# A change to a kernel

A Trainium2 kernel in raw Bass. Each change is traced through the code before it is run; then its result is given, and at the end why.

## The inputs

The reference program's inputs, by name, type and shape:

~~~text
x: float32 [64, 64, 1024]
itok_B_3_7: int32 [64]
itok_B_4_50: int32 [64]
L0_cond_A: float32 [8, 1024, 16]
L0_cond_B: float32 [8, 16, 1024]
L0_ffn_W_base: float32 [1024, 1024]
L0_ffn_b_base: float32 [1024]
L0_ffn_lora_A: float32 [16, 8, 1024]
L0_ffn_lora_B: float32 [16, 1024, 8]
L0_ffn_router_W: float32 [16, 1024]
L0_ffn_router_b: float32 [16]
L0_ffn_domain_prior: float32 [16]
L0_ffn_active: int32 [4]
L1_cond_A: float32 [64, 1024, 16]
L1_cond_B: float32 [64, 16, 1024]
L1_ffn_W: float32 [1024, 1024]
L1_ffn_b: float32 [1024]
L1_ffn_A: float32 [4, 8, 1024]
L1_ffn_Bm: float32 [4, 1024, 8]
L1_ffn_Wr: float32 [4, 1024]
~~~

## The kernel

This version passes the check below. Parts that the changes do not touch are left out, as marked.

~~~python
from contextlib import ExitStack
import concourse.bass as bass
from concourse import mybir
F32 = mybir.dt.float32
F32R = mybir.dt.float32r
BF16 = mybir.dt.bfloat16
I32 = mybir.dt.int32
ALU = mybir.AluOpType
ACT = mybir.ActivationFunctionType
AX = mybir.AxisListType
P = 128
D = 1024
KT = D // P
# ... lines 14 to 16 left out
GROUP = 8
STEPS = SEQS // GROUP
TOK = GROUP * LEN
HALF = TOK // 2
HSEQ = GROUP // 2
HR_ = HSEQ * RANK
ADAPT0 = 8
EXP = 4
ER = 8
LR = EXP * ER
FC = EXP * (ER + 1)
HC = P + LR + 2
CH = 4
KC = KT // CH
TT = TOK // P
SLOT = KT * RANK
PACK = KT * (2 * ER + 1) + 2
# ... lines 34 to 39 stand in the diff
L0ROWS = (slice(HR_, P), slice(0, HR_))
E0ROWS = (slice(HR_, HR_ + LR), slice(0, LR))
E1ROWS = (slice(HR_ + LR, P), slice(LR, 2 * LR))
def two_layer_adapter_lora(nc, x_in, id0_row, all_ids, a0, b0_tab, ab1_tab, w0, w1, exp0, exp0_rows,
                           exp1_in, exp1_rows, bias, identity, marks, out):
    with ExitStack() as ctx:
        def sb(name, shape, dt=F32):
            return ctx.enter_context(nc.sbuf_tensor(name, shape, dt))
        def split(name, shape):
            return sb(name + "_hi", shape, F32R), sb(name + "_lo", shape, F32R)
        def sem(name):
            return ctx.enter_context(nc.semaphore(name))
        def bank(name):
            return ctx.enter_context(nc.psum_tensor(name, [P, 512], F32))
        xraw = [sb(f"xraw{i}", [P, KT, TOK]) for i in range(2)]
        slots = [t[:, KC * i:KC * (i + 1), :].rearrange("p k t -> p (k t)") for t in xraw for i in range(CH)]
        xs = split("xs", [P, KT, HALF])
        abraw = sb("abraw", [P, GROUP, 2, SLOT])
# ... lines 58 to 64 stand in the diff
        k1 = split("k1", [P, TOK])
        k2 = split("k2", [P, TOK])
        c0s = split("c0s", [P, TOK])
        cm = sb("cm", [P, TOK])
        sel = sb("sel", [P, 2, P], F32R)
        hsb = sb("hsb", [P, 2, P])
# ... lines 71 to 79 stand in the diff
        ex = sb("ex", [P, TT, EXP])
        rs = sb("rs", [P, 2, TT])
        ident = sb("ident", [P, P])
        mark = sb("mark", [P, HALF + P], BF16)
        mask = mark[:, 0:HALF].rearrange("p (a t) -> p a t", a=1).to_broadcast([P, 2, HALF])
        adapter_of = mark[:, HALF:]
        idi = sb("idi", [P, 2, STEPS], I32)
        idf = sb("idf", [P, 2, STEPS])
        ids = sb("ids", [1, 2 * SEQS + EXP], I32)
        cb = sb("cb", [P, 2, EXP])
# ... lines 90 to 97 stand in the diff
        exp0_raw = lp[:, 0:EXP * PACK].rearrange("p (e n) -> p e n", e=EXP)
        exp0_zl = exp0_raw[:, :, 0:KT * (ER + 1)].rearrange("p e (k c) -> p e k c", k=KT)
        exp0_cols = exp0_raw[:, :, KT * (ER + 1):PACK - 2].rearrange("p e (k r) -> p e k r", k=KT)
# ... lines 101 to 112 stand in the diff
        w1_in = [sem(f"w1_in{i}") for i in range(WRING)]
        x_in_sem = [sem(f"x_in{i}") for i in range(CH)]
        gathered = sem("gathered")
        stored = [sem(f"stored{i}") for i in range(CH)]
# ... lines 117 to 124 stand in the diff
            sem(n) for n in ("f0_done", "f0_hi", "f0_lo", "bias_step", "ln_done"))
        x_hi, x_lo, x_lo_dve, x_used = (sem(n) for n in ("x_hi", "x_lo", "x_lo_dve", "x_used"))
        b_hi, b_lo, a_hi, a_lo = (sem(n) for n in ("b_hi", "b_lo", "a_hi", "a_lo"))
        cm_done, c0_hi, c0_lo, sel_built, sel_done = (
# ... lines 129 to 140 stand in the diff
            body(0, 0, False)
            with eng.Fori(0, (STEPS - 1 - apart) // 2) as turn:
                for u in range(2):
                    body(2 * turn + (u + 1), (u + 1) % 2, False)
            for g in range(STEPS - apart, STEPS):
                body(g, g % 2, g == STEPS - 1)
        def b_quarter(tensor, q):
            return tensor[:, :, q, :].rearrange("p k (b r) -> p b k r", b=HSEQ)
        def b_raw(q):
            seqs = slice(0, HSEQ) if q >= 2 else slice(HSEQ, GROUP)
            raw = abraw[:, seqs, 0, :] if q in (1, 2) else b0raw[:, seqs, :]
            return raw.rearrange("p b (k r) -> p b k r", k=KT)
        a_raw = abraw[:, :, 1, :].rearrange("p b (k r) -> p b k r", k=KT)
        def after_step(eng, signal, count):
            if not (isinstance(count, int) and count == 0):
                eng.wait_ge(signal, count)
        @block.sync
        def _(sp):
            def load_x(g, par, i):
                sp.dma_start(xraw[par][:, KC * i:KC * (i + 1), :],
                             x_in[bass.ds(g, 1), :, KC * i:KC * (i + 1), :]
                             .rearrange("a p k t -> p (a k) t")).then_inc(x_in_sem[i], 16)
            def pick(g):
                return [(sp.value_load(ids[0:1, bass.ds(g * GROUP + b, 1)], min_val=0, max_val=ADAPT0 - 1),
                         sp.value_load(ids[0:1, bass.ds(g * GROUP + (SEQS + b), 1)],
                                       min_val=0, max_val=SEQS - 1)) for b in range(GROUP)]
            def gather(picks, seqs):
                for b in seqs:
                    n0, n1 = picks[b]
                    sp.dma_start(b0raw[:, b, :],
                                 b0_tab[bass.ds(n0, 1)].rearrange("a p n -> p (a n)")).then_inc(gathered, 16)
                    sp.dma_start(abraw[:, b, :, :].rearrange("p a n -> p (a n)"),
                                 ab1_tab[bass.ds(n1, 1)].rearrange("a p n -> p (a n)")).then_inc(gathered, 16)
            def expert(e):
# ... lines 175 to 214 stand in the diff
            gather(picks, range(GROUP))
            for i in range(CH):
                if i == 0:
                    sp.wait_ge(w1_lo, KT)
                if i == CH - 1:
                    sp.wait_ge(rows_lo, 2)
                load_x(1, 1, i)
            def body(g, par, last):
                ahead = not (isinstance(g, int) and g >= STEPS - 2)
                if ahead:
                    picks = pick(g + 2)
                for i in range(CH):
                    sp.wait_ge(d_out, KT * g + KC * (i + 1))
                    sp.dma_start(out[bass.ds(g, 1), :, KC * i:KC * (i + 1), :]
                                 .rearrange("a p k t -> p (a k) t"),
                                 xraw[par][:, KC * i:KC * (i + 1), :]).then_inc(stored[i], 16)
                    if ahead:
                        if i == 0:
                            sp.wait_ge(a_lo, g + 2)
                        else:
                            sp.wait_ge(stored[i - 1], 16 * g + 16)
                            load_x(g + 2, par, i - 1)
                        gather(picks, range(2 * i, 2 * i + 2))
                if ahead:
                    sp.wait_ge(stored[CH - 1], 16 * g + 16)
                    load_x(g + 2, par, CH - 1)
            steps(sp, body, 3)
            for i in range(CH):
                sp.wait_ge(stored[i], 16 * STEPS)
        @block.tensor
        def _(pe):
            def product(acc, left, right, first=True, final=True):
                (lh, ll), (rh, rl) = left, right
# ... lines 248 to 258 stand in the diff
            ALL = slice(None)
            def project(g, half):
                if half == 0:
                    pe.wait_ge(b_lo, 4 * g + 4)
                    after_step(pe, cm_done, g)
                for kc in range(CH):
                    first_step = isinstance(g, int) and g == 0
                    if half == 0 or first_step:
                        pe.wait_ge(x_lo, (CH * half if first_step else 6 * g + 2) + kc + 1)
                    elif kc % 2 == 0:
                        pe.wait_ge(x_lo, 6 * g + 6 + kc // 2 + 1)
                    else:
                        pe.wait_ge(x_lo_dve, 2 * g + (kc // 2 - 1))
                    for k in range(KC * kc, KC * (kc + 1)):
                        cols = tuple(t[:, k, 2 - 2 * half:4 - 2 * half, :].rearrange("p a n -> p (a n)")
                                     for t in bst)
                        mm = product(ps_p[:, half * HALF:(half + 1) * HALF], cols, part(xs, ALL, k, ALL),
                                     k == 0, k == KT - 1)
                    mm.then_inc(x_used, 1)
            pe.wait_ge(a0_lo, 1)
            for k in range(KT):
# ... lines 280 to 287 stand in the diff
                             k == 0, k == KT - 1)
            mm.then_inc(f0_done, 1)
            pe.wait_ge(m0_copy, 2)
            pe.wait_ge(ident_in, 16)
            for k in range(KT):
                to = ps_d[2] if k < KT // 2 else ps_t
                mm = pe.transpose(to[:, (k % 4) * P:(k % 4 + 1) * P], m0f[:, k * P:(k + 1) * P], ident[:])
            mm.then_inc(m0t_done, 1)
            project(0, 0)
            project(0, 1)
            pe.wait_ge(m0t_lo, 2)
# ... lines 299 to 308 stand in the diff
                after_step(pe, c1_done, g)
                for half in range(2):
                    cols = slice(half * HALF, (half + 1) * HALF)
                    pe.matmul(ps_s[:, cols], sel[:, half, :], c0s[0][:, cols], start=True, stop=False,
                              skip_group_check=True)
# ... lines 314 to 331 stand in the diff
                        at = j * P + (j // 2) * HR_
                        mm = pe.transpose(ps_t[:, j * P:(j + 1) * P], lp[:, at:at + P], ident[:])
                    mm.then_inc(t_done, 1)
                pe.wait_ge(a_lo, g + 1)
                after_step(pe, d_out, KT * g)
                wide(0)
                pe.wait_ge(h_copied, g + 1)
                after_step(pe, l_lo, 4 * g)
                pe.transpose(ps_t[:, 0:P], hsb[:, 0, :], ident[:])
                pe.transpose(ps_t[:, P:2 * P], hsb[:, 1, :], ident[:]).then_inc(ht_done, 1)
                pe.wait_ge(k1_lo, g + 1)
                pe.wait_ge(f0_lo, 1)
# ... lines 344 to 356 stand in the diff
                    mm = product(ps_s[:, cols], part(hls, ALL, half, ALL), part(k2, ALL, cols), False, True)
                mm.then_inc(q_done, 1)
                if not last:
                    project(g + 1, 0)
                pe.wait_ge(c1_lo, 2 * g + 2)
                pe.wait_ge(f1_lo, 2 * g + 2)
                route(1, k2, f1s)
                if not last:
                    project(g + 1, 1)
                pe.wait_ge(l_done, 2 * g + 2)
                turn()
# ... lines 368 to 374 stand in the diff
                for m in range(KT):
                    if m >= 3:
                        pe.wait_ge(d_out, KT * g + m - 2)
                        from_layer0(m)
                    for half in range(2):
                        cols = slice(half * HALF, (half + 1) * HALF)
                        mm = product(ps_d[m % 3][:, cols], part(m1x, ALL, half, slice(m * P, (m + 1) * P)),
                                     part(k2, ALL, cols), False, True)
                    mm.then_inc(d_done, 1)
            steps(pe, body)
        @block.scalar
        def _(act):
            def copy(dst, src):
                return act.activation(dst, src, ACT.Copy)
            def split_x(g, par, half, chunks=range(CH)):
                n = 2 * g + half
                for i in chunks:
                    act.wait_ge(x_in_sem[i], 16 * g + 16)
                    if not (isinstance(n, int) and n == 0):
                        act.wait_ge(x_used, CH * n + (i + 1 - CH))
                    copy(xs[0][:, KC * i:KC * (i + 1), :],
                         xraw[par][:, KC * i:KC * (i + 1), half * HALF:(half + 1) * HALF]).then_inc(x_hi, 1)
            def split_b(g):
                act.wait_ge(gathered, 16 * 2 * GROUP * (g + 1))
                for q in QUARTERS:
                    copy(b_quarter(bst[0], q), b_raw(q)).then_inc(b_hi, 1)
            def split_a(g):
                act.wait_ge(gathered, 16 * 2 * GROUP * (g + 1))
                copy(a1s[0][:].rearrange("p k (b r) -> p b k r", b=GROUP), a_raw).then_inc(a_hi, 1)
            def c0_high(g):
                act.wait_ge(cm_done, g + 1)
                copy(c0s[0][:], cm[:]).then_inc(c0_hi, 1)
            act.wait_ge(a0_in, 16)
# ... lines 408 to 445 stand in the diff
                    c0_high(0)
            act.wait_ge(rows_in, 16 * (EXP + 1))
            for half in range(2):
                copy(m1x[0][L0ROWS[half], half, :], rows_raw[L0ROWS[0], :]).then_inc(rows_hi, 1)
            def body(g, par, last):
                act.wait_ge(h_sum, 2 * g + 2)
# ... lines 452 to 469 stand in the diff
                copy(hts[0][:], ps_t[:, 0:P]).then_inc(ht_hi, 1)
                for half in range(2):
                    rows = E0ROWS[half]
                    copy(hls[0][rows, half, :], ps_t[rows, P:2 * P]).then_inc(ht_hi, 1)
                softmax_exp(0)
# ... lines 475 to 486 stand in the diff
                    copy(k2[0][L1ROWS[half], cols], cm[L1ROWS[half], cols]).then_inc(c1_hi, 1)
                if not last:
                    split_x(g + 1, 1 - par, 1)
                softmax_exp(1)
                if not last:
                    split_a(g + 1)
                coef_high(1)
                if not last:
                    c0_high(g + 1)
            steps(act, body)
        @block.vector
        def _(dve):
            def low(dst, whole, high):
                return dve.tensor_tensor(dst, whole, high.bitcast(F32), ALU.subtract)
            def masked(g):
                dve.wait_ge(x_used, 2 * CH * (g + 1))
                dve.tensor_tensor(cm[:].rearrange("p (a t) -> p a t", a=2),
                                  ps_p[:].rearrange("p (a t) -> p a t", a=2), mask, ALU.mult).then_inc(cm_done, 1)
            def select(g):
                after_step(dve, sel_done, g)
                for half in range(2):
                    dve.tensor_scalar(sel[:, half, :], adapter_of, idf[:, half, bass.ds(g, 1)], None,
                                      ALU.is_equal).then_inc(sel_built, 1)
            def c0_low(g):
                dve.wait_ge(c0_hi, g + 1)
                low(c0s[1][:], cm[:], c0s[0][:]).then_inc(c0_lo, 1)
            def split_b(g):
                for n, q in enumerate(QUARTERS):
                    dve.wait_ge(b_hi, 4 * g + n + 1)
                    low(b_quarter(bst[1], q), b_raw(q), b_quarter(bst[0], q)).then_inc(b_lo, 1)
            def split_x_odd(g, par):
                for i in (1, 3):
# ... lines 519 to 525 stand in the diff
            dve.wait_ge(a0_hi, 1)
            low(a1s[1][:].rearrange("p k n -> p (k n)"), a0raw, a1s[0][:].rearrange("p k n -> p (k n)")
# ... lines 528 to 558 stand in the diff
            dve.memset(lp[:], 0.0).then_inc(init_done, 1)
            dve.wait_ge(marks_in, 32)
# ... lines 561 to 567 stand in the diff
                    select(0)
                    c0_low(0)
            dve.wait_ge(rows_hi, 2)
            for half in range(2):
                low(m1x[1][L0ROWS[half], half, :], rows_raw[L0ROWS[0], :], m1x[0][L0ROWS[0], 0, :]
                    ).then_inc(rows_lo, 1)
            dve.wait_ge(init_done, 2)
            def body(g, par, last):
                whole = hsb[:].rearrange("p a n -> p (a n)")
                dve.wait_ge(h_done, g + 1)
                for half in range(2):
                    dve.tensor_reduce(whole[L1ROWS[half], 0:HC],
                                      ps_h[L1ROWS[1 - half], 0:2 * HC].rearrange("p (a n) -> p n a", a=2),
# ... lines 581 to 609 stand in the diff
                    dve.tensor_reduce(rs[:, 0, :], ex[:], AX.X, ALU.add).then_inc(sm_step, 1)
                    dve.wait_ge(sm_step, at + 4)
                    dve.reciprocal(rs[:, 1, :], rs[:, 0, :]).then_inc(sm_step, 1)
                    dve.wait_ge(sm_step, at + 5)
                    dve.scalar_tensor_tensor(out=lg[:], in0=ex[:], scalar=2.0,
                                             in1=rs[:, 1, :].rearrange("p (j a) -> p j a", a=1)
                                             .to_broadcast([P, TT, EXP]),
                                             op0=ALU.mult, op1=ALU.mult).then_inc(alpha_done, 1)
# ... lines 618 to 624 stand in the diff
                dve.wait_ge(ht_hi, 3 * g + 3)
                low(hts[1][:], ps_t[:, 0:P], hts[0][:])
                for half in range(2):
                    rows = E0ROWS[half]
                    ins = low(hls[1][rows, half, :], ps_t[rows, P:2 * P], hls[0][rows, half, :])
                ins.then_inc(ht_lo, 1)
# ... lines 631 to 644 stand in the diff
                                         op0=ALU.add, op1=ALU.mult).then_inc(qm_done, 1)
                dve.wait_ge(qm_done, g + 1)
                dve.tensor_tensor(cm[:], cm[:], ps_s[:], ALU.add).then_inc(c1_done, 1)
                for half in range(2):
                    cols = slice(half * HALF, (half + 1) * HALF)
# ... lines 650 to 656 stand in the diff
                coef_low(1)
                if not last:
                    masked(g + 1)
                for m in range(KT):
                    dve.wait_ge(d_done, KT * g + m + 1)
                    dve.scalar_tensor_tensor(out=xraw[par][:, m, :], in0=ps_d[m % 3][:],
                                             scalar=bsum[:, m:m + 1], in1=xraw[par][:, m, :],
                                             op0=ALU.add, op1=ALU.add).then_inc(d_out, 1)
                    if not last and m == 1:
                        select(g + 1)
# ... lines 667 to 670 left out
        def _(pool):
            def low(dst, whole, high):
                return pool.tensor_tensor(dst, whole, high.bitcast(F32), ALU.subtract)
            def split_x(g, par, half, chunks):
                for i in chunks:
                    pool.wait_ge(x_hi, 2 * CH * g + CH * half + i + 1)
                    low(xs[1][:, KC * i:KC * (i + 1), :],
                        xraw[par][:, KC * i:KC * (i + 1), half * HALF:(half + 1) * HALF],
                        xs[0][:, KC * i:KC * (i + 1), :]).then_inc(x_lo, 1)
            def split_a(g):
                pool.wait_ge(a_hi, g + 1)
                low(a1s[1][:].rearrange("p k (b r) -> p b k r", b=GROUP), a_raw,
                    a1s[0][:].rearrange("p k (b r) -> p b k r", b=GROUP)).then_inc(a_lo, 1)
            split_x(0, 0, 0, range(CH))
            split_a(0)
            split_x(0, 0, 1, range(CH))
            def body(g, par, last):
                if not last:
                    split_x(g + 1, 1 - par, 0, range(CH))
# ... lines 690 to 692 left out
def kernel(x, itok_B_3_7, itok_B_4_50, L0_cond_A, L0_cond_B, L0_ffn_W_base, L0_ffn_b_base, L0_ffn_lora_A,
# ... lines 694 to 708 left out
    marks = np.concatenate([
# ... lines 710 to 712 left out
    row_ids = np.repeat(id0.reshape(STEPS, 2, HSEQ).transpose(1, 2, 0), RANK, axis=1)
    none = np.full_like(row_ids[0], -1)
    named = {
        "x_in": x.reshape(STEPS, TOK, KT, P).transpose(0, 3, 2, 1),
        "id0_row": np.stack([np.concatenate([none, row_ids[0]]), np.concatenate([row_ids[1], none])], axis=1),
# ... lines 718 to 723 left out
        "w0": W0.T.reshape(KT, P, D),
        "w1": W1.T.reshape(KT, P, D),
        "exp0": np.concatenate([
            tiles(np.concatenate([EA, RW[:, None, :]], axis=1)).transpose(0, 2, 3, 1).reshape(n_exp, P, -1),
            EB.reshape(n_exp, KT, P, ER).transpose(0, 2, 1, 3).reshape(n_exp, P, -1),
            np.repeat(np.stack([Rb, prior], axis=1)[:, None, :], P, axis=1)], axis=2),
        "exp0_rows": EB.transpose(0, 2, 1),
        "exp1_in": tiles(np.concatenate([LA, WR[:, None, :]], axis=1)).transpose(2, 3, 0, 1).reshape(P, -1),
        "exp1_rows": LB.transpose(0, 2, 1).reshape(LR, D),
        "bias": tiles(np.stack([b0, b1])).transpose(1, 0, 2),
        "identity": np.eye(P, dtype=np.float32),
        "marks": marks,
# ... lines 736 to 746 left out
    return y.transpose(0, 3, 2, 1).reshape(SEQS, LEN, D)
~~~

## The check

Each version is built for the chip and then run in the instruction-level simulator with its race detector on. The run must end, and the outputs must be finite and agree with the reference within bounds. A version can fail by a data race, a semaphore race, a deadlock, NaN or inf, wrong values, a read of memory that it has not written, or a refusal by the build. The simulator fills memory that was never written with NaN and refuses most reads of bytes that still belong to an earlier tile.

## Change 1, to the kernel above

~~~diff
--- before.py
+++ after.py
@@ -34,6 +34,10 @@
 SLOTS = 2 * CH
 SPARE = SLOTS - 1
 WRING = 3
+WIDE = D + FC
+WIDE_PARTS = ((slice(0, 384), 0), (slice(768, WIDE), 1), (slice(384, 768), 2))
+F_PART = 1
+F_AT = D - 768
 QUARTERS = (2, 3, 0, 1)
 EPS = 1e-12
 L1ROWS = (slice(0, HR_), slice(HR_, P))
@@ -58,7 +62,7 @@
         b0raw = sb("b0raw", [P, GROUP, SLOT])
         bst = split("bst", [P, KT, 4, HR_])
         a1s = split("a1s", [P, KT, GROUP * RANK])
-        w1s = split("w1s", [P, KT, D])
+        w1s = split("w1s", [P, KT, WIDE])
         m0s = split("m0s", [P, D])
         hr = sb("hr", [P, KT, 2, HC], F32R)
         m1x = split("m1x", [P, 2, D])
@@ -71,9 +75,8 @@
         hb = hsb[:, 1, LR:LR + 1]
         hts = tuple(t[:, 0:P] for t in c0s)
         hls = split("hls", [P, 2, P])
-        f0s = split("f0s", [P, FC])
-        f1s = split("f1s", [P, 2, FC])
-        exp1s = sb("exp1s", [P, KT, 2, FC], F32R)
+        f0s = sb("f0s", [P, 2, FC], F32R)
+        f1s = sb("f1s", [P, 2, 2, FC], F32R)
         lp = sb("lp", [P, TT * P + HR_])
         lg = sb("lg", [P, TT, EXP])
         mx = sb("mx", [P, TT])
@@ -90,8 +93,8 @@
         bia = sb("bia", [P, 2, KT])
         bsum = sb("bsum", [P, KT])
         hr_hi, hr_lo = hr[:, :, 0, :], hr[:, :, 1, :]
-        exp1_hi, exp1_lo = exp1s[:, :, 0, :], exp1s[:, :, 1, :]
-        f1f = hsb[:, 0, 0:FC]
+        exp1_hi, exp1_lo = (w[:, :, D:WIDE] for w in w1s)
+        zs = hsb[:].rearrange("p a n -> p (a n)")[:, 0:TT * FC].rearrange("p (j e c) -> p j e c", j=TT, e=EXP)
         a0raw = m0f = rows_raw = slots[SPARE]
         w0raw = [slots[k] if k < SPARE else slots[CH - 1] for k in range(KT)]
         w1raw = [slots[CH + k % WRING] for k in range(KT)]
@@ -101,12 +104,9 @@
         exp0_routerb, exp0_prior = exp0_raw[:, :, PACK - 2], exp0_raw[:, :, PACK - 1]
         exp0s = tuple(t[:, 0:KT * FC].rearrange("p (k c) -> p k c", c=FC) for t in c0s)
         exp1_raw = cm[:, 0:KT * FC].rearrange("p (k c) -> p k c", c=FC)
-        w0s = tuple(m[:] for m in m1x)
+        w0s = tuple(w[:, :, 0:D] for w in w1s)
         ps_p, ps_s, ps_z, ps_h, ps_t = (bank(n) for n in ("ps_p", "ps_s", "ps_z", "ps_h", "ps_t"))
         ps_d = [bank(f"ps_d{i}") for i in range(3)]
-        z_of = [ps_z[:, i * TT * FC:(i + 1) * TT * FC].rearrange("p (j e c) -> p j e c", j=TT, e=EXP)
-                for i in range(2)]
-        ps_f = ps_h[:, 2 * HC:2 * HC + 2 * FC]
         ids_in, ident_in, marks_in, exp0_in, exp1_sem, rows_in, a0_in = (
             sem(n) for n in ("ids_in", "ident_in", "marks_in", "exp0_in", "exp1_in", "rows_in", "a0_in"))
         w0_in = [sem(f"w0_in{i}") for i in range(KT)]
@@ -117,8 +117,8 @@
         init_done = sem("init_done")
         a0_hi, a0_lo, small_hi, small_lo, rows_hi, rows_lo = (
             sem(n) for n in ("a0_hi", "a0_lo", "small_hi", "small_lo", "rows_hi", "rows_lo"))
-        w0_hi, w0_lo, w0_used, w1_hi, w1_lo = (
-            sem(n) for n in ("w0_hi", "w0_lo", "w0_used", "w1_hi", "w1_lo"))
+        w0_hi, w0_lo, w1_hi, w1_lo = (
+            sem(n) for n in ("w0_hi", "w0_lo", "w1_hi", "w1_lo"))
         m0_done, m0_hi, m0_copy, m0_lo, m0t_done, m0t_hi, m0t_lo = (
             sem(n) for n in ("m0_done", "m0_hi", "m0_copy", "m0_lo", "m0t_done", "m0t_hi", "m0t_lo"))
         f0_done, f0_hi, f0_lo, bias_step, ln_done = (
@@ -129,12 +129,12 @@
             sem(n) for n in ("cm_done", "c0_hi", "c0_lo", "sel_built", "sel_done"))
         k1_hi, k1_lo, h_done, h_sum, h_copied, ht_done, ht_hi, ht_lo = (
             sem(n) for n in ("k1_hi", "k1_lo", "h_done", "h_sum", "h_copied", "ht_done", "ht_hi", "ht_lo"))
-        m1_done, m1_hi, m1_lo, f1_done, f1_sum, f1_hi, f1_lo = (
-            sem(n) for n in ("m1_done", "m1_hi", "m1_lo", "f1_done", "f1_sum", "f1_hi", "f1_lo"))
+        m1_done, m1_hi, m1_lo, f1_hi, f1_lo = (
+            sem(n) for n in ("m1_done", "m1_hi", "m1_lo", "f1_hi", "f1_lo"))
         z_done, sm_step, exp_done, alpha_done, l_done, t_done, l_hi, l_lo = (
             sem(n) for n in ("z_done", "sm_step", "exp_done", "alpha_done", "l_done", "t_done", "l_hi", "l_lo"))
-        q_done, qm_done, c1_done, c1_hi, c1_lo = (
-            sem(n) for n in ("q_done", "qm_done", "c1_done", "c1_hi", "c1_lo"))
+        z_sum, q_done, qm_done, c1_done, c1_hi, c1_lo = (
+            sem(n) for n in ("z_sum", "q_done", "qm_done", "c1_done", "c1_hi", "c1_lo"))
         d_done, d_out = sem("d_done"), sem("d_out")
         block = ctx.enter_context(nc.Block())
         def steps(eng, body, apart=1):
@@ -175,40 +175,40 @@
                 return sp.value_load(ids[0:1, 2 * SEQS + e:2 * SEQS + e + 1], min_val=0, max_val=15)
             sp.dma_start(ids[:], all_ids).then_inc(ids_in, 16)
             sp.dma_start(a0raw, a0).then_inc(a0_in, 16)
-            for k in range(KT):
-                if k == SPARE:
-                    sp.wait_ge(w0_lo, CH)
+            for k in range(SPARE):
                 sp.dma_start(w0raw[k], w0[k]).then_inc(w0_in[k], 16)
-                if k == 2:
-                    sp.wait_ge(ids_in, 16)
-                    experts = [expert(e) for e in range(EXP)]
-                    for e, n in enumerate(experts):
-                        sp.dma_start(exp0_raw[:, e, :], exp0[bass.ds(n, 1)].rearrange("a p n -> p (a n)")
-                                     ).then_inc(exp0_in, 16)
-                if k == 3:
-                    sp.dma_start(ident[:], identity).then_inc(ident_in, 16)
-                    sp.dma_start(exp1_raw.rearrange("p k c -> p (k c)"), exp1_in).then_inc(exp1_sem, 16)
-                    sp.dma_start(bia[:], bias).then_inc(exp1_sem, 16)
-                    picks = pick(0)
-                if k >= 4:
-                    gather(picks, range(2 * k - 8, 2 * k - 6))
-            for i in range(CH):
-                if i == CH - 1:
-                    sp.wait_ge(w0_lo, KT)
-                load_x(0, 0, i)
-                if i == 0:
-                    sp.dma_start(mark[:], marks).then_inc(marks_in, 16)
-                    sp.dma_start(idi[:], id0_row).then_inc(marks_in, 16)
+            sp.wait_ge(ids_in, 16)
+            experts = [expert(e) for e in range(EXP)]
+            for e, n in enumerate(experts):
+                sp.dma_start(exp0_raw[:, e, :], exp0[bass.ds(n, 1)].rearrange("a p n -> p (a n)")
+                             ).then_inc(exp0_in, 16)
+            picks = pick(0)
+            sp.wait_ge(w0_lo, CH)
+            sp.dma_start(w0raw[SPARE], w0[SPARE]).then_inc(w0_in[SPARE], 16)
+            sp.dma_start(ident[:], identity).then_inc(ident_in, 16)
+            gather(picks, range(HSEQ))
+            load_x(0, 0, 0)
+            gather(picks, range(HSEQ, GROUP))
+            load_x(0, 0, 1)
+            sp.dma_start(exp1_raw.rearrange("p k c -> p (k c)"), exp1_in).then_inc(exp1_sem, 16)
+            sp.dma_start(bia[:], bias).then_inc(exp1_sem, 16)
+            load_x(0, 0, 2)
+            sp.wait_ge(w0_lo, KT)
+            load_x(0, 0, CH - 1)
+            sp.dma_start(mark[:], marks).then_inc(marks_in, 16)
+            sp.dma_start(idi[:], id0_row).then_inc(marks_in, 16)
             for k in range(KT):
                 if k >= WRING:
                     sp.wait_ge(w1_lo, k - WRING + 1)
                 sp.dma_start(w1raw[k], w1[k]).then_inc(w1_in[k % WRING], 16)
-            sp.wait_ge(m0t_done, 1)
-            for e, n in enumerate(experts):
-                r0 = E0ROWS[0].start + e * ER
-                sp.dma_start(rows_raw[r0:r0 + ER, :],
-                             exp0_rows[bass.ds(n, 1)].rearrange("a r o -> (a r) o")).then_inc(rows_in, 16)
-            sp.dma_start(rows_raw[E1ROWS[0], :], exp1_rows).then_inc(rows_in, 16)
+                if k == 4:
+                    sp.wait_ge(m0t_done, 1)
+                    for e, n in enumerate(experts):
+                        r0 = E0ROWS[0].start + e * ER
+                        sp.dma_start(rows_raw[r0:r0 + ER, :],
+                                     exp0_rows[bass.ds(n, 1)].rearrange("a r o -> (a r) o")
+                                     ).then_inc(rows_in, 16)
+                    sp.dma_start(rows_raw[E1ROWS[0], :], exp1_rows).then_inc(rows_in, 16)
             picks = pick(1)
             sp.wait_ge(b_lo, 4)
             sp.wait_ge(a_lo, 1)
@@ -248,11 +248,11 @@
                 pe.matmul(acc, lh, rh, start=first, stop=False, skip_group_check=True)
                 pe.matmul(acc, lh, rl, start=False, stop=False, skip_group_check=True)
                 return pe.matmul(acc, ll, rh, start=False, stop=final, skip_group_check=True)
-            def stacked(acc, high, low, right, k):
+            def stacked(acc, high, low, right, first=True, final=True):
                 n = right.shape[-1]
-                pe.matmul(acc, high, right.rearrange("p a n -> p (a n)"), start=(k == 0), stop=False,
+                pe.matmul(acc, high, right.rearrange("p a n -> p (a n)"), start=first, stop=False,
                           skip_group_check=True)
-                return pe.matmul(acc[:, 0:n], low, right[:, 0, :], start=False, stop=(k == KT - 1),
+                return pe.matmul(acc[:, 0:n], low, right[:, 0, :], start=False, stop=final,
                                  skip_group_check=True)
             def part(pair, *index):
                 return tuple(t[index] for t in pair)
@@ -280,8 +280,8 @@
                 pe.wait_ge(w0_lo, k + 1)
                 for h in range(2):
                     mm = product(ps_d[h][:], part(a1s, ALL, k, ALL),
-                                 tuple(w[:, k % 2, h * 512:(h + 1) * 512] for w in w0s), k == 0, k == KT - 1)
-                mm.then_inc(w0_used, 1)
+                                 tuple(w[:, k, h * 512:(h + 1) * 512] for w in w0s), k == 0, k == KT - 1)
+            mm.then_inc(m0_done, 1)
             pe.wait_ge(small_lo, 1)
             for k in range(KT):
                 mm = product(ps_z[:, 0:FC], part(a1s, ALL, k, ALL), part(exp0s, ALL, k, ALL),
@@ -299,10 +299,11 @@
             pe.wait_ge(small_lo, 4)
             pe.wait_ge(init_done, 2)
             def body(g, par, last):
-                after_step(pe, f1_lo, 2 * g)
+                after_step(pe, h_sum, 2 * g)
                 for k in range(KT):
                     high, low = (t[:, k, 1:3, :].rearrange("p a n -> p (a n)") for t in bst)
-                    mm = stacked(ps_h[:, 0:2 * HC], high, low, hr[:, k, :, :], k)
+                    mm = stacked(ps_h[:, 0:2 * HC], high, low, hr[:, k, :, :],
+                                 k == 0, k == KT - 1)
                 mm.then_inc(h_done, 1)
                 pe.wait_ge(sel_built, 2 * g + 2)
                 pe.wait_ge(c0_lo, g + 1)
@@ -314,18 +315,19 @@
                     mm = pe.matmul(ps_s[:, cols], sel[:, half, :], c0s[1][:, cols], start=False, stop=True,
                                    skip_group_check=True)
                 mm.then_inc(sel_done, 1)
-                def wide(h):
+                def wide(n):
+                    cols, at = WIDE_PARTS[n]
                     for k in range(KT):
-                        if isinstance(g, int) and g == 0 and h == 0:
+                        if isinstance(g, int) and g == 0 and n == 0:
                             pe.wait_ge(w1_lo, k + 1)
-                        mm = product(ps_d[h][:], part(a1s, ALL, k, ALL),
-                                     part(w1s, ALL, k, slice(h * 512, (h + 1) * 512)), k == 0, k == KT - 1)
+                        mm = product(ps_d[at][:, 0:cols.stop - cols.start], part(a1s, ALL, k, ALL),
+                                     part(w1s, ALL, k, cols), k == 0, k == KT - 1)
                     mm.then_inc(m1_done, 1)
                 def route(layer, coefs, weights):
                     for j in range(TT):
-                        w = part(weights, ALL, j // 2, ALL) if layer else part(weights, ALL, ALL)
-                        at = layer * TT * FC + j * FC
-                        mm = product(ps_z[:, at:at + FC], part(coefs, ALL, slice(j * P, (j + 1) * P)), w)
+                        high, low = part(coefs, ALL, slice(j * P, (j + 1) * P))
+                        mm = stacked(ps_z[:, j * 2 * FC:(j + 1) * 2 * FC], high, low,
+                                     weights[:, j // 2, :, :] if layer else weights[:])
                     mm.then_inc(z_done, 1)
                 def turn():
                     for j in range(TT):
@@ -344,13 +346,11 @@
                 after_step(pe, l_done, 2 * g)
                 route(0, k1, f0s)
                 wide(1)
+                wide(2)
                 pe.wait_ge(l_done, 2 * g + 1)
                 pe.wait_ge(ht_lo, g + 1)
                 turn()
                 product(ps_s[:], part(hts, ALL, ALL), part(k1, ALL, ALL), True, False)
-                for k in range(KT):
-                    mm = stacked(ps_f, a1s[0][:, k, :], a1s[1][:, k, :], exp1s[:, k, :, :], k)
-                mm.then_inc(f1_done, 1)
                 pe.wait_ge(l_lo, 4 * g + 2)
                 for half in range(2):
                     cols = slice(half * HALF, (half + 1) * HALF)
@@ -368,7 +368,7 @@
                 def from_layer0(m):
                     product(ps_d[m % 3][:], part(m0s, ALL, slice(m * P, (m + 1) * P)), part(k1, ALL, ALL),
                             True, False)
-                pe.wait_ge(m1_lo, 4 * g + 4)
+                pe.wait_ge(m1_lo, 6 * g + 6)
                 for m in range(3):
                     from_layer0(m)
                 pe.wait_ge(l_lo, 4 * g + 4)
@@ -408,38 +408,36 @@
             copy(a1s[0][:].rearrange("p k n -> p (k n)"), a0raw).then_inc(a0_hi, 1)
             for k in range(KT):
                 act.wait_ge(w0_in[k], 16)
-                if k >= 2:
-                    act.wait_ge(w0_used, k - 1)
-                copy(w0s[0][:, k % 2, :], w0raw[k]).then_inc(w0_hi, 1)
-                if k == 4:
+                copy(w0s[0][:, k, :], w0raw[k]).then_inc(w0_hi, 1)
+                if k == 6:
                     act.wait_ge(exp0_in, 16 * EXP)
                     copy(exp0s[0].rearrange("p k (e c) -> p e k c", e=EXP), exp0_zl).then_inc(small_hi, 1)
                     copy(hr_hi[:, :, P:P + LR].rearrange("p k (e r) -> p e k r", e=EXP), exp0_cols
                          ).then_inc(small_hi, 1)
-                if k == 6:
-                    act.wait_ge(exp1_sem, 32)
-                    copy(exp1_hi, exp1_raw).then_inc(small_hi, 1)
-                    copy(hr_hi[:, :, P + LR:P + LR + 1], bia[:, 0, :].rearrange("p (k a) -> p k a", a=1)
-                         ).then_inc(small_hi, 1)
-            act.wait_ge(w0_used, KT)
+            act.wait_ge(bias_step, 1)
+            act.activation(cb[:, 1, :], cb[:, 0, :], ACT.Ln).then_inc(ln_done, 1)
+            act.activation(ex[:, 0, :], cb[:, 0, :], ACT.Exp)
+            act.wait_ge(m0_done, 1)
             act.wait_ge(a0_lo, 1)
             for h in range(2):
+                copy(m0f[:, h * 512:(h + 1) * 512], ps_d[h][:]).then_inc(m0_copy, 1)
                 copy(m0s[0][:, h * 512:(h + 1) * 512], ps_d[h][:]).then_inc(m0_hi, 1)
-                copy(m0f[:, h * 512:(h + 1) * 512], ps_d[h][:]).then_inc(m0_copy, 1)
             act.wait_ge(f0_done, 1)
-            copy(f0s[0][:], ps_z[:, 0:FC]).then_inc(f0_hi, 1)
+            copy(f0s[:, 0, :], ps_z[:, 0:FC]).then_inc(f0_hi, 1)
             split_b(0)
             act.wait_ge(m0t_done, 1)
             for h, src in enumerate((ps_d[2], ps_t)):
                 copy(hr_hi[:, 4 * h:4 * h + 4, 0:P], src[:].rearrange("p (k n) -> p k n", n=P)
                      ).then_inc(m0t_hi, 1)
             split_x(0, 0, 0)
+            act.wait_ge(exp1_sem, 32)
+            copy(exp1_hi, exp1_raw).then_inc(small_hi, 1)
+            copy(hr_hi[:, :, P + LR:P + LR + 1], bia[:, 0, :].rearrange("p (k a) -> p k a", a=1)
+                 ).then_inc(small_hi, 1)
             split_a(0)
-            act.wait_ge(bias_step, 2)
-            act.activation(cb[:, 1, :], cb[:, 0, :], ACT.Ln).then_inc(ln_done, 1)
             for k in range(KT):
                 act.wait_ge(w1_in[k % WRING], 16 * (k // WRING + 1))
-                copy(w1s[0][:, k, :], w1raw[k]).then_inc(w1_hi, 1)
+                copy(w1s[0][:, k, 0:D], w1raw[k]).then_inc(w1_hi, 1)
                 if k < CH:
                     split_x(0, 0, 1, [k])
                 if k == 5:
@@ -452,18 +450,23 @@
                 copy(hsb[:, 1, HR_:HR_ + LR], hsb[:, 1, 0:LR]).then_inc(h_copied, 1)
                 act.wait_ge(sel_done, g + 1)
                 copy(k1[0][:], ps_s[:]).then_inc(k1_hi, 1)
-                act.wait_ge(m1_done, 2 * g + 1)
-                def wide_high(h):
+                def wide_high(n):
+                    cols, at = WIDE_PARTS[n]
+                    width = min(cols.stop, D) - cols.start
+                    act.wait_ge(m1_done, 3 * g + n + 1)
                     for half in range(2):
-                        copy(m1x[0][L1ROWS[half], half, h * 512:(h + 1) * 512],
-                             ps_d[h][L1ROWS[half], :]).then_inc(m1_hi, 1)
+                        copy(m1x[0][L1ROWS[half], half, cols.start:cols.start + width],
+                             ps_d[at][L1ROWS[half], 0:width]).then_inc(m1_hi, 1)
+                        if n == F_PART:
+                            copy(f1s[L1ROWS[half], half, 0, :], ps_d[at][L1ROWS[half], F_AT:F_AT + FC]
+                                 ).then_inc(f1_hi, 1)
                 def coef_high(layer):
                     act.wait_ge(t_done, 2 * g + layer + 1)
                     for half in range(2):
                         rows, cols = (E0ROWS, E1ROWS)[layer][half], slice(half * HALF, (half + 1) * HALF)
                         copy(k2[0][rows, cols], ps_t[rows, cols]).then_inc(l_hi, 1)
                 def softmax_exp(layer):
-                    act.wait_ge(sm_step, 10 * g + 5 * layer + 3)
+                    act.wait_ge(sm_step, 9 * g + 4 * layer + 3)
                     act.activation(ex[:], lg[:], ACT.Exp).then_inc(exp_done, 1)
                 wide_high(0)
                 act.wait_ge(ht_done, g + 1)
@@ -475,12 +478,9 @@
                 if not last:
                     split_b(g + 1)
                     split_x(g + 1, 1 - par, 0)
+                wide_high(1)
                 coef_high(0)
-                act.wait_ge(m1_done, 2 * g + 2)
-                wide_high(1)
-                act.wait_ge(f1_sum, g + 1)
-                for half in range(2):
-                    copy(f1s[0][L1ROWS[half], half, :], f1f[L1ROWS[half], :]).then_inc(f1_hi, 1)
+                wide_high(2)
                 act.wait_ge(c1_done, g + 1)
                 for half in range(2):
                     cols = slice(half * HALF, (half + 1) * HALF)
@@ -519,7 +519,7 @@
                     dve.wait_ge(x_hi, 2 * CH * g + CH + i + 1)
                     low(xs[1][:, KC * i:KC * (i + 1), :], xraw[par][:, KC * i:KC * (i + 1), HALF:],
                         xs[0][:, KC * i:KC * (i + 1), :]).then_inc(x_lo_dve, 1)
-            for t in (*hls, *f1s, *k2):
+            for t in (*hls, f1s, *k2):
                 dve.memset(t[:].bitcast(F32), 0.0)
             dve.memset(hr[:, :, :, HC - 1:HC].bitcast(F32), 0.0)
             dve.memset(hsb[:, 1, :], 0.0).then_inc(init_done, 1)
@@ -528,31 +528,30 @@
                 ).then_inc(a0_lo, 1)
             for k in range(KT):
                 dve.wait_ge(w0_hi, k + 1)
-                low(w0s[1][:, k % 2, :], w0raw[k], w0s[0][:, k % 2, :]).then_inc(w0_lo, 1)
-                if k == 4:
+                low(w0s[1][:, k, :], w0raw[k], w0s[0][:, k, :]).then_inc(w0_lo, 1)
+                if k == 6:
                     dve.wait_ge(small_hi, 2)
                     low(exp0s[1].rearrange("p k (e c) -> p e k c", e=EXP), exp0_zl,
                         exp0s[0].rearrange("p k (e c) -> p e k c", e=EXP)).then_inc(small_lo, 1)
                     low(hr_lo[:, :, P:P + LR].rearrange("p k (e r) -> p e k r", e=EXP), exp0_cols,
                         hr_hi[:, :, P:P + LR].rearrange("p k (e r) -> p e k r", e=EXP)).then_inc(small_lo, 1)
-                if k == 6:
-                    dve.wait_ge(small_hi, 4)
-                    low(exp1_lo, exp1_raw, exp1_hi).then_inc(small_lo, 1)
-                    low(hr_lo[:, :, P + LR:P + LR + 1], bia[:, 0, :].rearrange("p (k a) -> p k a", a=1),
-                        hr_hi[:, :, P + LR:P + LR + 1]).then_inc(small_lo, 1)
+                    dve.tensor_scalar(cb[:, 0, :], exp0_prior, EPS, None, ALU.add).then_inc(bias_step, 1)
             for h in range(2):
-                dve.wait_ge(m0_copy, h + 1)
+                dve.wait_ge(m0_hi, h + 1)
                 low(m0s[1][:, h * 512:(h + 1) * 512], ps_d[h][:], m0s[0][:, h * 512:(h + 1) * 512]
                     ).then_inc(m0_lo, 1)
-            dve.tensor_tensor(bsum[:], bia[:, 0, :], bia[:, 1, :], ALU.add).then_inc(bias_step, 1)
-            dve.tensor_scalar(cb[:, 0, :], exp0_prior, EPS, None, ALU.add).then_inc(bias_step, 1)
             dve.wait_ge(f0_hi, 1)
-            low(f0s[1][:], ps_z[:, 0:FC], f0s[0][:]).then_inc(f0_lo, 1)
+            low(f0s[:, 1, :], ps_z[:, 0:FC], f0s[:, 0, :]).then_inc(f0_lo, 1)
             split_b(0)
             for h, src in enumerate((ps_d[2], ps_t)):
                 dve.wait_ge(m0t_hi, h + 1)
                 low(hr_lo[:, 4 * h:4 * h + 4, 0:P], src[:].rearrange("p (k n) -> p k n", n=P),
                     hr_hi[:, 4 * h:4 * h + 4, 0:P]).then_inc(m0t_lo, 1)
+            dve.wait_ge(small_hi, 4)
+            low(exp1_lo, exp1_raw, exp1_hi).then_inc(small_lo, 1)
+            low(hr_lo[:, :, P + LR:P + LR + 1], bia[:, 0, :].rearrange("p (k a) -> p k a", a=1),
+                hr_hi[:, :, P + LR:P + LR + 1]).then_inc(small_lo, 1)
+            dve.tensor_tensor(bsum[:], bia[:, 0, :], bia[:, 1, :], ALU.add).then_inc(bias_step, 1)
             dve.wait_ge(ln_done, 1)
             dve.tensor_tensor(cb[:, 0, :], cb[:, 1, :], exp0_routerb, ALU.add).then_inc(bias_step, 1)
             dve.wait_ge(bias_step, 3)
@@ -561,7 +560,7 @@
             dve.tensor_copy(idf[:], idi[:]).then_inc(bias_step, 1)
             for k in range(KT):
                 dve.wait_ge(w1_hi, k + 1)
-                low(w1s[1][:, k, :], w1raw[k], w1s[0][:, k, :]).then_inc(w1_lo, 1)
+                low(w1s[1][:, k, 0:D], w1raw[k], w1s[0][:, k, 0:D]).then_inc(w1_lo, 1)
                 if k == 5:
                     dve.wait_ge(bias_step, 4)
                     masked(0)
@@ -581,29 +580,39 @@
                                       AX.X, ALU.add).then_inc(h_sum, 1)
                 dve.wait_ge(k1_hi, g + 1)
                 low(k1[1][:], ps_s[:], k1[0][:]).then_inc(k1_lo, 1)
-                def wide_low(h):
+                def wide_low(n):
+                    cols, at = WIDE_PARTS[n]
+                    width = min(cols.stop, D) - cols.start
+                    to = slice(cols.start, cols.start + width)
                     for half in range(2):
-                        dve.wait_ge(m1_hi, 4 * g + 2 * h + half + 1)
-                        low(m1x[1][L1ROWS[half], half, h * 512:(h + 1) * 512], ps_d[h][L1ROWS[half], :],
-                            m1x[0][L1ROWS[half], half, h * 512:(h + 1) * 512]).then_inc(m1_lo, 1)
+                        dve.wait_ge(m1_hi, 6 * g + 2 * n + half + 1)
+                        low(m1x[1][L1ROWS[half], half, to], ps_d[at][L1ROWS[half], 0:width],
+                            m1x[0][L1ROWS[half], half, to]).then_inc(m1_lo, 1)
+                        if n == F_PART:
+                            dve.wait_ge(f1_hi, 2 * g + half + 1)
+                            low(f1s[L1ROWS[half], half, 1, :], ps_d[at][L1ROWS[half], F_AT:F_AT + FC],
+                                f1s[L1ROWS[half], half, 0, :]).then_inc(f1_lo, 1)
                 def coef_low(layer):
                     for half in range(2):
                         rows, cols = (E0ROWS, E1ROWS)[layer][half], slice(half * HALF, (half + 1) * HALF)
                         dve.wait_ge(l_hi, 4 * g + 2 * layer + half + 1)
                         low(k2[1][rows, cols], ps_t[rows, cols], k2[0][rows, cols]).then_inc(l_lo, 1)
                 def softmax(layer):
-                    z = z_of[layer]
-                    at = 10 * g + 5 * layer
+                    at = 9 * g + (4 if layer else 0)
                     dve.wait_ge(z_done, 2 * g + layer + 1)
+                    dve.tensor_reduce(zs, ps_z[:, 0:TT * 2 * FC].rearrange("p (j a e c) -> p j e c a", j=TT,
+                                                                           a=2, e=EXP),
+                                      AX.X, ALU.add).then_inc(z_sum, 1)
+                    dve.wait_ge(z_sum, 2 * g + layer + 1)
+                    logits = zs[:, :, :, ER]
                     if layer == 0:
-                        dve.tensor_tensor(lg[:], z[:, :, :, ER],
-                                          cb[:, 0:1, :].to_broadcast([P, TT, EXP]), ALU.add).then_inc(sm_step, 1)
-                    else:
-                        dve.tensor_copy(lg[:], z[:, :, :, ER]).then_inc(sm_step, 1)
-                    dve.wait_ge(sm_step, at + 1)
-                    dve.tensor_reduce(mx[:], lg[:], AX.X, ALU.max).then_inc(sm_step, 1)
+                        dve.tensor_tensor(lg[:], logits, cb[:, 0:1, :].to_broadcast([P, TT, EXP]), ALU.add
+                                          ).then_inc(sm_step, 1)
+                        dve.wait_ge(sm_step, at + 1)
+                        logits = lg[:]
+                    dve.tensor_reduce(mx[:], logits, AX.X, ALU.max).then_inc(sm_step, 1)
                     dve.wait_ge(sm_step, at + 2)
-                    dve.tensor_tensor(lg[:], lg[:],
+                    dve.tensor_tensor(lg[:], logits,
                                       mx[:].rearrange("p (j a) -> p j a", a=1).to_broadcast([P, TT, EXP]),
                                       ALU.subtract).then_inc(sm_step, 1)
                     dve.wait_ge(exp_done, 2 * g + layer + 1)
@@ -618,7 +627,7 @@
                     dve.wait_ge(alpha_done, 2 * g + layer + 1)
                     to = lp[:, HR_:HR_ + TT * P].rearrange("p (j e r) -> p j e r", j=TT, r=ER)[
                         :, :, layer * EXP:(layer + 1) * EXP, :]
-                    dve.tensor_tensor(to, z[:, :, :, 0:ER],
+                    dve.tensor_tensor(to, zs[:, :, :, 0:ER],
                                       lg[:].rearrange("p j (e a) -> p j e a", a=1)
                                       .to_broadcast([P, TT, EXP, ER]), ALU.mult).then_inc(l_done, 1)
                 wide_low(0)
@@ -631,14 +640,8 @@
                 softmax(0)
                 if not last:
                     split_b(g + 1)
+                wide_low(1)
                 coef_low(0)
-                dve.wait_ge(f1_done, g + 1)
-                dve.tensor_reduce(f1f, ps_f.rearrange("p (a n) -> p n a", a=2), AX.X, ALU.add
-                                  ).then_inc(f1_sum, 1)
-                for half in range(2):
-                    dve.wait_ge(f1_hi, 2 * g + half + 1)
-                    low(f1s[1][L1ROWS[half], half, :], f1f[L1ROWS[half], :], f1s[0][L1ROWS[half], half, :]
-                        ).then_inc(f1_lo, 1)
                 dve.wait_ge(q_done, g + 1)
                 q = ps_s[:].rearrange("p (a t) -> p a t", a=2)
                 dve.scalar_tensor_tensor(out=q, in0=q, scalar=hb, in1=mask,
@@ -650,7 +653,7 @@
                     dve.wait_ge(c1_hi, 2 * g + half + 1)
                     low(k2[1][L1ROWS[half], cols], cm[L1ROWS[half], cols], k2[0][L1ROWS[half], cols]
                         ).then_inc(c1_lo, 1)
-                wide_low(1)
+                wide_low(2)
                 if not last:
                     split_x_odd(g + 1, 1 - par)
                 softmax(1)
~~~

### Trace

1. The diff in order.
- Constants: WIDE = 1060. WIDE_PARTS gives columns 0:384 to `ps_d[0]`, 768:1060 to `ps_d[1]`, 384:768 to `ps_d[2]`. F_AT = 256.
- `w1s` widens by 36 columns, `exp1s` goes and `exp1_hi/lo` become its tail. `f0s`/`f1s` become single F32R tensors. `zs` lies over `hsb`, and `w0s` over `w1s` instead of `m1x`.
- Semaphores: `w0_used`, `f1_done`, `f1_sum` go. `z_sum` arrives, and `m0_done` gains an increment and a wait.
- SP: the prologue loads are reordered, and the expert rows load at k == 4.
- PE: `stacked` gets flags, `wide` has three parts, `route` uses `stacked` on a shared `ps_z` region, and the waits on `h_sum` and `m1_lo` change.
- Act: prologue order, an extra Exp into `ex`, `wide_high` in three parts with f1 copies.
- DVE: matching lows, a reduce into `zs`, and renumbered `sm_step`.

2. Space. `w1s` grows by 2·8·36·4 = 2304 bytes per partition, and `exp1s` gave back 8·2·36·4 = 2304. `f0s` and `f1s` keep their totals. Net zero.

3. Could W1 overwrite W0 in `w1s` too early? Act passes `act.wait_ge(m0_done, 1)`, raised by the last W0 product, before the W1 copies. DVE writes the low halves only after `w1_hi`. Both are ordered.

4. Slots. `w0raw[7]` is `slots[3]`, loaded after `w0_lo` ≥ 4, when k = 3 has been read. x chunks 0 to 2 use slots 0 to 2, also past that wait. Chunk 3 follows `w0_lo` ≥ 8, and so do the W1 loads into slots 4 to 6. `rows_raw` is `slots[7]`, written after `m0t_done`, when the transposes have read `m0f`.

5. Can the prologue hang? SP at k == 4 needs `m0t_done`. PE reaches it from `m0_done`, `small_lo` ≥ 1, `m0_copy` ≥ 2 and `ident_in`, none of which needs W1. Act at k = 6 needs `exp0_in`, issued before SP waits for `w0_lo` ≥ 4. DVE raises `bias_step` to 1 at k = 6, before Act's wait. W1 chunk 3 needs `w1_lo` ≥ 1, and the `split_a` before it needs gathers already queued. No cycle appears.

6. Act's extra Exp reads `cb[:, 0, :]` after the Ln that raises `ln_done`. Could DVE overwrite it while waiting only on `ln_done`? DVE has earlier waited for `m0_hi`, `f0_hi` and `small_hi` ≥ 4, raised by later Act instructions. ScalarE's queue is strict FIFO. The access closes there.

7. `m0` evacuation. Act copies `m0f`, then `m0s[0]` from `ps_d[h]`. DVE waits for `m0_hi`, now the second read, so the two engines do not read one bank together.

8. `zs` covers flat columns 0:144 of `hsb`. `hb` is flat 160, untouched. The head transposes of `hsb` precede `route(0)` on PE, and DVE waits `z_done` first. The next step's `h_sum` reduces rewrite 0:162 on all rows. The reduce input has free dims 4, 4, 9, 2, four in all, and the output three; a 4-D operand layout fits.

9. `ps_z`: j writes columns 72j to 72j+71, ending at 288, in one bank. Each j group finishes before the next `start` clears bits. Layer 1 overwrites layer 0 after PE waited for `l_done` ≥ 2g+1. Next step waits `l_done` 2g. Ordered.

10. `sm_step`: layer 0 makes five increments to 9g+5, layer 1 four to 9g+9. Layer 1 has at = 9g+4: max is 9g+6 = at+2, subtract 9g+7, which Act awaits, sum at+4, reciprocal at+5. Counts agree for g = 0, 1 and the last.

11. The removed `f1_lo` wait at body start guarded `ps_f` in `ps_h`; only the h reduces read that bank now, and `h_sum` ≥ 2g covers both. `m1_done` makes 3 per step, `m1_hi` and `m1_lo` 6, `f1_hi` and `f1_lo` 2. At g = 0, part 1 uses `m1_hi` 3 and 4; at g = 1, 9 and 10. They match. `wide(0)` follows `d_out` ≥ 8g, so all three banks are free.

12. `f1s` zeros are set before `init_done`, which PE waits for before any `m1_done`. Act's writes to the active rows follow that. The rows of `m1x` are all written: the L0 ones from `rows_raw`, the L1 ones by the three parts.

13. Who reads `ps_d[1]` during part 1? Act issues, for half 0, `copy(m1x..., ps_d[at][L1ROWS[half], 0:width]).then_inc(m1_hi, 1)` and then `copy(f1s[L1ROWS[half], half, 0, :], ps_d[at][L1ROWS[half], F_AT:F_AT + FC])`. With HR_ = 64 both read partitions 0:64, quadrants 0 and 1.

14. DVE waits `m1_hi` ≥ 6g+3, raised by the first copy, and at once reads `ps_d[at][L1ROWS[half], 0:width]`, partitions 0:64 of the same bank. Its wait for `f1_hi` ≥ 2g+1 comes only after that subtraction. Does anything order Act's f1 read against this DVE read? Act goes straight to it with no wait, and DVE needs nothing from it. They are unordered.

15. Columns 0:256 and 256:292 are disjoint and both are reads. The Trainium skill's PSUM page says that ScalarE-read with VectorE-read on one bank × quadrant raises `PSUM_COLLISION`, disjoint columns included, and that colliding reads return wrong data. So disjoint columns do not close it.

16. Half 1 repeats it: Act's f1 read of partitions 64:128 follows `m1_hi` ≥ 6g+4, which releases DVE's read of the same rows, unless DVE is late. The old `wide_high` had Act on half 1 while DVE was on half 0, in different quadrants. `coef_high` also separates quadrants: 64:96 against 0:32.

17. Timing: before part 1, Act at a non-last step runs `split_b(g + 1)` and four x copies of 512 elements each, while DVE has only softmax and `split_b`. DVE is probably already waiting at `m1_hi`, so the overlap is likely from the first step.

18. Weighing: waits, counts, space and SBUF lifetimes close. The open place is Act's f1 copy out of `ps_d[1]` against DVE's low subtraction in the same quadrants, ordered by nothing. The forecast is a PSUM bank conflict in step 0; the doubt is whether the detector reports two reads.

Verdict before the run: it fails with a data race (chance of passing: 30 in 100).

### Result

The version failed with a data race.

~~~text
PsumBankConflict: PSUM bank conflict (core 0): DVE READ(ps_d1) and the earlier Activation READ(ps_d1) both use PSUM bank 6, partitions 0-31, and nothing orders them: the earlier instruction is Activation instruction #64 and engine DVE is only synchronized with Activation instructions through #63.
Prior Instruction I-3354 : ACT Activation out=[dt.float32r@f1s_set:[[144, 64], [1, 36]]] in=[dt.float32@ps_d1_set+256:[[512, 64], [1, 36]], 0, 1, 0] func=ActivationFunctionType.Copy  update:S[f1_hi]++1
Current Instruction I-3778 : DVE TensorTensor wait:S[m1_hi]>=3 out=[dt.float32r@m1x_lo_set+768:[[2048, 64], [1, 256]]] in=[dt.float32@ps_d1_set:[[512, 64], [1, 256]], dt.float32@m1x_hi_set+768:[[2048, 64], [1, 256]]] op=AluOpType.subtract  update:S[m1_lo]++1
~~~

## Trying a fix

Steps 13 to 16 found it. Instruction #64 is I-3354, the f1 copy; I-3778 waits only for `m1_hi` ≥ 3, raised by #63. DVE's first read of each half must follow `f1_hi`; moving the printed `f1s` block first supplies that for both halves.

~~~diff
--- before.py
+++ after.py
@@ -586,11 +586,11 @@
                     to = slice(cols.start, cols.start + width)
                     for half in range(2):
-                        dve.wait_ge(m1_hi, 6 * g + 2 * n + half + 1)
-                        low(m1x[1][L1ROWS[half], half, to], ps_d[at][L1ROWS[half], 0:width],
-                            m1x[0][L1ROWS[half], half, to]).then_inc(m1_lo, 1)
                         if n == F_PART:
                             dve.wait_ge(f1_hi, 2 * g + half + 1)
                             low(f1s[L1ROWS[half], half, 1, :], ps_d[at][L1ROWS[half], F_AT:F_AT + FC],
                                 f1s[L1ROWS[half], half, 0, :]).then_inc(f1_lo, 1)
+                        dve.wait_ge(m1_hi, 6 * g + 2 * n + half + 1)
+                        low(m1x[1][L1ROWS[half], half, to], ps_d[at][L1ROWS[half], 0:width],
+                            m1x[0][L1ROWS[half], half, to]).then_inc(m1_lo, 1)
                 def coef_low(layer):
                     for half in range(2):
~~~

Act raises `f1_hi` after both of its reads of a half, so DVE now enters those quadrants only when Act has moved to the other half. Every count and the space total stay as they were. No new cycle arises, because Act's f1 copy needs nothing from DVE's subtraction. What remains is a second fault hidden behind step 0, in the reordered prologue or the shared `zs` and `ps_z` regions; the traced waits there hold. Chance of passing: 84 in 100.

The patched version passed the check.

The patched version passed, which confirms that the missing order was the fault; it was not run on a chip. The patch cures it and gives up only DVE's subtraction beside Act's `f1s` copy. The cause's "must follow `f1_hi`" is too strong: issuing that copy before the `m1x` copy in `wide_high` would let `m1_hi` cover both reads. The forecast's "moved to the other half" fits half 0 only; after half 1 Act goes on to `coef_high(0)`.

## Why change 1 failed

Two engines may not use one PSUM bank and quadrant at once, even for two reads of disjoint columns; the rule comes from the message and the PSUM page. Before the change, `wide_high` read each half of a `ps_d` bank once, so `m1_hi` marked Act's last read there, and Act copied `f1s` from `f1f` in SBUF. On a chip, reads that overlapped would raise `PSUM_COLLISION` and mostly return wrong data. That overlap on a chip is not run.

The trace in hindsight. The forecast was right, and by the real cause. Step 14 decided it, and step 15 kept disjoint columns from closing the doubt; both hold.

The result settles step 18's doubt whether two reads are reported. The half-1 case of step 16 is not named by the message; the patched version's loop covers it too. Step 17 is a likelihood about timing, and the message, which rests on missing order, does not measure it.

To carry over. When a change packs a second result into a PSUM bank and evacuates it with an extra read, check that each of its reads is ordered, one way or the other, against every access by another engine to that bank and quadrant. Where a semaphore releases the other engine after those reads, the count it waits for must cover the last read, not only the first; disjoint columns and read-only access do not help.
